# A change to a kernel

A Trainium2 kernel in raw Bass. Each change is traced through the code before it is run; then its result is given, and at the end why.

## The inputs

The reference program's inputs, by name, type and shape:

~~~text
x: float32 [2, 1024, 256]
ctx_1024: float32 [2, 154, 256]
g_xattn: float32 [4]
g_ffn: float32 [4]
L0_xattn_Wq: float32 [256, 256]
L0_xattn_Wk: float32 [256, 256]
L0_xattn_Wv: float32 [256, 256]
L0_xattn_gru_wih: float32 [768, 256]
L0_xattn_gru_whh: float32 [768, 256]
L0_xattn_gru_bih: float32 [768]
L0_xattn_gru_bhh: float32 [768]
L0_xattn_slot_norm_w: float32 [256]
L0_xattn_input_norm_w: float32 [256]
L0_ffn_packed_weight: int32 [16384]
L0_ffn_weight_scale: float32 [1]
L0_ffn_bias: float32 [256]
L1_xattn_wq: float32 [256, 256]
L1_xattn_bq: float32 [256]
L1_xattn_wk: float32 [256, 256]
L1_xattn_bk: float32 [256]
L1_xattn_wv: float32 [256, 256]
L1_xattn_bv: float32 [256]
L1_xattn_wo: float32 [256, 256]
L1_xattn_bo: float32 [256]
L1_ffn_weight: float32 [256, 256]
L1_ffn_aux_weight1: float32 [256, 256]
L1_ffn_aux_weight2: float32 [256, 256]
L1_ffn_bias: float32 [256]
L2_xattn_Wq: float32 [256, 256]
L2_xattn_bq: float32 [256]
L2_xattn_Wk: float32 [256, 256]
L2_xattn_bk: float32 [256]
L2_xattn_Wv: float32 [256, 256]
L2_xattn_bv: float32 [256]
L2_xattn_Wo: float32 [256, 256]
L2_xattn_bo: float32 [256]
L2_ffn_Wr: float32 [8, 256]
L2_ffn_br: float32 [8]
L2_ffn_W1: float32 [8, 1024, 256]
L2_ffn_b1: float32 [8, 1024]
L2_ffn_W2: float32 [8, 256, 1024]
L2_ffn_b2: float32 [8, 256]
L3_xattn_Wq: float32 [256, 256]
L3_xattn_bq: float32 [256]
L3_xattn_Wk: float32 [256, 256]
L3_xattn_bk: float32 [256]
L3_xattn_Wv: float32 [256, 256]
L3_xattn_bv: float32 [256]
L3_ffn_router_w: float32 [32, 256]
L3_ffn_router_bias: float32 [32]
L3_ffn_gate_w: float32 [32, 128, 256]
L3_ffn_up_w: float32 [32, 128, 256]
L3_ffn_down_w: float32 [32, 256, 128]
L3_ffn_sgate_w: float32 [512, 256]
L3_ffn_sup_w: float32 [512, 256]
L3_ffn_sdown_w: float32 [256, 512]
~~~

## The kernel

This version passes the check below. Parts that the changes do not touch are left out, as marked.

~~~python
import itertools
from contextlib import ExitStack
import concourse.bass as bass
from concourse import mybir
F32 = mybir.dt.float32
BF16 = mybir.dt.bfloat16
I32 = mybir.dt.int32
U32 = mybir.dt.uint32
ALU = mybir.AluOpType
ACT = mybir.ActivationFunctionType
AX = mybir.AxisListType
P = 128
B, S, D, M = 2, 1024, 256, 154
C = D // P
T = B * S // P
GT = 4
GN = GT * P
# ... lines 18 to 25 left out
E4, K4, F4 = 32, 4, 128
NT4 = K4 * T + E4
NQ = NT4 // 4
REGION = T
SPARE = E4 * REGION
EX = 12
DX = D + EX
# ... lines 33 to 39 stand in the diff
NEWTON = 3
class Chain:
    def __init__(self, eng, sem, per_turn=0, turn=0):
        self.eng, self.sem, self.n = eng, sem, 0
        self.base, self.per_turn = turn * per_turn, per_turn
    def step(self, ins):
        ins.then_inc(self.sem, 1)
        self.n += 1
# ... lines 48 to 53 left out
        self.sem, self.base, n = sem, {}, 0
# ... lines 55 to 57 left out
    def at(self, stage, n):
        return self.sem, self.base[stage] + n
class Alternate:
    def __init__(self, even, odd):
        self.series = even, odd
    def of(self, stage):
        return self.series[stage % 2].sem
    def at(self, stage, n):
        return self.series[stage % 2].at(stage, n)
def weight(ap):
    return ap.rearrange("(c p) n -> p c n", p=P)
def build(nc, d, out, last_stage):
    ctx = ExitStack()
    with ctx:
        def sb(name, shape, dt=F32):
            return ctx.enter_context(nc.sbuf_tensor(name, shape, dt))
        def sem(name):
            return ctx.enter_context(nc.semaphore(name))
        def series(name, totals):
            return Series(sem(name), totals)
        psum = ctx.enter_context(nc.psum_tensor("psum", [P, 8, 512], F32))
        bank = [psum[:, i] for i in range(8)]
        x_tok = sb("x_tok", [P, T, D])
        ident = sb("ident", [P, P])
# ... lines 82 to 84 left out
        arena = sb("arena", [P, 32768])
        used = [0]
# ... lines 87 to 92 left out
        xn = sb("xn", [P, G, GT, DX])
# ... lines 94 to 144 left out
        used[0] = 0
# ... lines 146 to 172 left out
        scale_ln = sb("scale_ln", [P, G, GT])
        pidx = sb("pidx", [P, 2], I32)
        pcol = sb("pcol", [P, 1])
        side = sb("side", [P, 4608])
# ... lines 177 to 184 stand in the diff
        yout = side[:, 3592:4104].rearrange("p (u n) -> p u n", u=2)
# ... lines 186 to 195 stand in the diff
        kpT6 = carve(C * BM).rearrange("p (c n) -> p c n", c=C)
        kq6 = carve(C * BM).rearrange("p (c n) -> p c n", c=C)
        bias6 = carve(BM)
        bq6 = carve(C * P).rearrange("p (c n) -> p c n", c=C)
        vals6 = carve(B * D).rearrange("p (b n) -> p b n", b=B)
        vals6R = carve(B * D).rearrange("p (b n) -> p b n", b=B)
        sc6 = carve(2 * GT * M).rearrange("p (u t m) -> p u t m", u=2, t=GT)
# ... lines 203 to 212 stand in the diff
        wr7 = side[:, 4224:4224 + C * E4].rearrange("p (c n) -> p c n", c=C)
        br7 = side[:, 4288:4288 + E4]
# ... lines 215 to 230 stand in the diff
        iota_e = sb("iota_e", [P, 32])
        iota_n = sb("iota_n", [P, 96])
        zeros = sb("zeros", [P, DX])
        route = {}
        for s_, E_, K_, NT_, region in ((5, E2, 1, NT2, xq[:].rearrange("p u n -> p (u n)").bitcast(F32)),
                                      (7, E4, K4, NT4, arena[:, TAIL:TAIL + 2172])):
            at = [0]
            def part(cols, dt=F32):
                r = region[:, at[0]:at[0] + cols]
                at[0] += cols
                return r if dt is F32 else r.bitcast(dt)
            TT = T if s_ == 5 else GT
            route[s_] = dict(
                E=E_, K=K_, NT=NT_,
# ... lines 245 to 247 left out
                index_f=part(TT * K_).rearrange("p (t k) -> p t k", k=K_),
                hot=part(TT * K_ * E_ // 2, BF16).rearrange("p (t k e) -> p t k e", t=TT, k=K_),
                any_hot=part(TT * E_ // 2, BF16).rearrange("p (t e) -> p t e", t=TT),
                earlier=part((T + 1) * E_ // 2, BF16).rearrange("p (t e) -> p t e", t=T + 1),
                place=part(TT * E_).rearrange("p (t e) -> p t e", t=TT),
                picked=(part(T * E_).rearrange("p (t e) -> p t e", t=T) if s_ == 5 else
                        part(GT * 2 * E4).rearrange("p (t k e) -> p t k e", t=GT, k=2)),
                slot=part(T * K_).rearrange("p (t k) -> p t k", k=K_),
                slot_i=part(T * K_, I32).rearrange("p (t k) -> p t k", k=K_),
# ... lines 257 to 263 stand in the diff
                route[5] |= dict(start=part(2 * E_))
            else:
                route[7] |= dict(share=part(GT * K_).rearrange("p (t k) -> p t k", k=K_), total=part(GT),
                                 gap_b=part(P // 2, BF16), rowid=part(NT_), unused_row=part(NT_), first_row=part(NT_, I32))
            assert at[0] <= region.shape[1], at[0]
        SLOTS = 2 * G
        ZEROINGS = 1 + (SPARE + 1 + 63) // 64
        r7 = route[7]
# ... lines 272 to 295 left out
        def slot(n):
            count = iter(range(16))
# ... lines 298 to 303 left out
            def ahead(*op):
# ... lines 305 to 387 left out
        cvec_ready = series("cvec_ready", {l: 1 for l in range(2)})
# ... lines 389 to 393 left out
        rows_summed = sem("rows_summed")
        ln_ready = {s: sem(f"ln_ready{s}") for s in (3, 4, 6, 7)}
        route_consts = sem("route_consts")
# ... lines 397 to 402 stand in the diff
        count_done, tiles_ready, start_done, passed_ready, expert_done, expert_ready = (
# ... lines 404 to 418 stand in the diff
         qgate_ready, qhid_ready, qhidT_ready, w7_loaded) = (
            sem(k) for k in ("shares_shifted", "shares_exp", "shared_hid", "shared_done", "shared_added", "shared_down",
# ... lines 421 to 427 stand in the diff
        scored6, scores_read6, max_ready6, exp_ready6, turned6, main_copied6, rest_copied6, pv_done6 = (
            sem(k) for k in ("scored6", "scores_read6", "max_ready6", "exp_ready6", "turned6", "main_copied6",
                             "rest_copied6", "pv_done6"))
# ... lines 431 to 433 left out
        xn_ready = Alternate(series("xn_ready_even", {s: G for s in (0, 2, 4, 6)}), series("xn_ready_odd", {s: G for s in (1, 3, 5, 7)}))
        turned = series("turned", {0: G * C, 1: G * C, 5: G * C, 6: 2 * G * C})
        xnT_ready = series("xnT_ready", {0: G * C, 1: G * C, 5: G * C, 6: 2 * G * C})
# ... lines 437 to 456 left out
        gate_done = {k: sem(f"gate_{k}_done") for k in ("hn", "r", "z", "xn")}
        gate_read = {k: sem(f"gate_{k}_read") for k in ("hn", "r", "z", "xn")}
# ... lines 459 to 466 left out
        def route_constants_gpsimd(pool):
            pool.memset(zeros[:], 0.0).then_inc(route_consts, 1)
            pool.memset(ones_bf[:], 1.0).then_inc(route_consts, 1)
# ... lines 470 to 529 left out
        def hot_vector(dve, ch, g):
# ... lines 531 to 533 left out
                dve.memset(r["earlier"][:, 0], 0.0).then_inc(earlier_ready.sem, 1)
            dve.wait_ge(*logits_done.at(7, g + 1))
            dve.tensor_tensor(r["logits"], logit_bank.rearrange("p (t e) -> p t e", t=GT),
                              br7.unsqueeze(1).broadcast_to([P, GT, E4]), ALU.add).then_inc(logits_read.sem, 1)
# ... lines 538 to 563 left out
                dve.tensor_tensor(r["earlier"][:, n + 1], r["earlier"][:, n], r["any_hot"][:, t],
                                  ALU.add).then_inc(earlier_ready.sem, 1)
# ... lines 566 to 590 left out
        def tiles_vector(dve, ch):
# ... lines 592 to 596 left out
            ch.step(dve.tensor_copy(r["count"][0:E4, 0:1], r["count_i"][0:E4, 1:2]))
            ch.settle()
            ch.step(dve.tensor_scalar(r["count"][0:E4, 2:3], r["count"][0:E4, 0:1], -1.0, float(REGION), ALU.mult, ALU.add))
            ch.settle()
            ch.step(dve.tensor_scalar(r["gap_b"][0:E4], ones[0:E4], r["count"][0:E4, 2:3], None, ALU.mult))
            dve.tensor_scalar(r["tiles_b"][0:E4], ones[0:E4], r["count"][0:E4, 0:1], None, ALU.mult).then_inc(tiles_ready.sem, 1)
# ... lines 603 to 605 left out
            ch.step(dve.tensor_copy(r["count"][0:E4, 1:2], bank[4][0:E4, 128:129]))
            ch.settle()
            dve.tensor_scalar(r["passed"][0:E4], iota_n[0:E4, 0:NT4], r["count"][0:E4, 1:2], None,
                              ALU.is_ge).then_inc(passed_ready.sem, 1)
        def rows_vector(dve, ch):
# ... lines 611 to 621 left out
            ch.step(dve.tensor_copy(r["expert"][0:1, 0:NQ], quad[:, :, 0]))
            ch.settle()
            dve.tensor_scalar(rowid, rowid, pcol[:], None, ALU.add).then_inc(expert_ready.sem, 1)
        def route_tensor(pe, s, wr, wr_loaded, free):
            r = route[s]
            E = r["E"]
# ... lines 628 to 640 left out
            pe.wait_ge(*earlier_ready.at(s, T))
            pe.wait_ge(*hot_ready.at(s, G))
            for n in range(T):
                dst = bank[4][:, n * E:(n + 1) * E]
                ins = pe.matmul(dst, before[:], r["any_hot"][:, n], start=True, stop=(n == 0))
                if n:
                    ins = pe.matmul(dst, ones_bf[:], r["earlier"][:, n], start=False, stop=True)
            ins.then_inc(ranks_done.sem, 1)
            pe.matmul(bank[5][0:E, 0:1], r["earlier"][:, T], ones_bf[:, 0:1], start=True, stop=True).then_inc(count_done.sem, 1)
            pe.wait_ge(*tiles_ready.at(s, 1))
            pe.matmul(bank[6][:, 0:E], r["tiles_b"][0:E], upto[0:E, 0, 0:E], start=True, stop=True)
# ... lines 652 to 658 stand in the diff
                if g >= 2:
                    act.wait_ge(*logits_done.at(s, g - 1))
                copy_turned(act, s, g, place(s, g))
        def route_vector(dve, ch, s, br):
            r = route[s]
            E, K, NT = r["E"], r["K"], r["NT"]
            dve.wait_ge(route_consts, 7)
            for g in range(G):
                ts_ = slice(g * GT, (g + 1) * GT)
                dve.wait_ge(*logits_done.at(s, g + 1))
                dve.tensor_tensor(r["logits"][:, ts_], bank[2 + g % 2][:, 0:GT * E].rearrange("p (t e) -> p t e", t=GT),
                                  br.unsqueeze(1).broadcast_to([P, GT, E]), ALU.add).then_inc(logits_read.sem, 1)
# ... lines 671 to 692 left out
                        ins = dve.tensor_tensor(r["earlier"][:, n + 1], r["earlier"][:, n], r["any_hot"][:, n], ALU.add)
                    else:
                        ins = dve.tensor_copy(r["earlier"][:, 1], r["any_hot"][:, 0])
                    ins.then_inc(earlier_ready.sem, 1)
            dve.wait_ge(*count_done.at(s, 1))
            ch.step(dve.tensor_scalar(r["count_i"][0:E, 0:1], bank[5][0:E, 0:1], P - 1.0, None, ALU.add))
            ch.settle()
            ch.step(dve.tensor_scalar(r["count_i"][0:E, 1:2], r["count_i"][0:E, 0:1], 7, None, ALU.arith_shift_right))
            ch.settle()
            ch.step(dve.tensor_copy(r["count"][0:E, 0:1], r["count_i"][0:E, 1:2]))
            ch.settle()
            dve.tensor_scalar(r["tiles_b"][0:E], ones[0:E], r["count"][0:E, 0:1], None, ALU.mult).then_inc(tiles_ready.sem, 1)
            dve.wait_ge(*start_done.at(s, 1))
# ... lines 706 to 712 stand in the diff
                                             bank[4][:, 0:T * E].rearrange("p (t e) -> p t e", t=T), ALU.mult, ALU.add))
            ch.settle()
            for k in range(K):
                ch.step(dve.tensor_tensor(r["picked"], r["hot"][:, :, k], r["place"], ALU.mult))
# ... lines 717 to 726 left out
            dve.tensor_copy(r["expert"][0:1], r["expert_f"][0:1]).then_inc(expert_ready.sem, 1)
        def scatter_gpsimd(pool):
# ... lines 729 to 731 left out
            for n in range(T):
                pool.indirect_dma_start(xs5, bass.IndirectOffsetOnAxis(route[5]["slot_i"][:, n, 0:1].bitcast(U32), 0),
                                        xn[:, n // GT, n % GT, 0:D5], None).then_inc(scattered.sem, 16)
        def scatter7_gpsimd(pool, g):
            pool.wait_ge(*slots_ready.at(7, g + 1))
            for t in range(GT):
                n = g * GT + t
                for k in range(K4):
                    pool.indirect_dma_start(xs7, bass.IndirectOffsetOnAxis(r7["slot_i"][:, n, k:k + 1].bitcast(U32), 0),
                                            xn[:, g, t], None).then_inc(scattered.sem, 16)
                if t < GT - 1:
                    pool.wait_ge(*scattered.at(7, 16 * K4 * (n + 1)))
# ... lines 744 to 775 left out
        def share_scalar(act, g):
            act.wait_ge(shares_shifted, g + 1)
            act.activation(route[7]["share"], route[7]["share"], ACT.Exp).then_inc(shares_exp, 1)
# ... lines 779 to 781 left out
        def shared_gate_vector(dve, ch, k):
# ... lines 783 to 789 left out
            dve.scalar_tensor_tensor(hshared[:, h], tanh_s[:, k % 2], 0.5, up, ALU.mult, ALU.mult).then_inc(shared_hid, 1)
        def shared_add_vector(dve, g):
            for half in range(2):
                dve.wait_ge(shared_down, 2 * g + half + 1)
                t0 = g * GT + 2 * half
                xs = x_tok[:, t0:t0 + 2].rearrange("p t d -> p (t d)")
                dve.scalar_tensor_tensor(xs, bank[6 + half], gain(7), xs, ALU.mult, ALU.add).then_inc(shared_added, 1)
# ... lines 797 to 802 left out
        def quads_sync(sp):
            def load(q, u):
                for t in range(4):
                    row = sp.value_load(first_row[0:1, bass.ds(4 * q + t, 1)], min_val=0, max_val=SPARE * P)
                    sp.dma_start(qin[:, u, t], xs7[bass.ds(row, P), :]).then_inc(in_loaded[u].sem, 16)
            sp.wait_ge(*expert_ready.at(7, 1))
            sp.wait_ge(*scattered.at(7, T * K4 * 16))
# ... lines 810 to 812 left out
            sp.dma_start(DW[:, 24:32], d["down"][24 * F4:32 * F4].rearrange("(e p) n -> p e n", p=P)).then_inc(w7_loaded, 16)
            def step(q, u):
                sp.wait_ge(*in_turned.at(7, 2 * (q + 1)))
                sp.wait_ge(selected7, q + 1)
                load(q + 2, u)
# ... lines 818 to 820 left out
            for u in range(2):
                sp.wait_ge(*sent[u].at(7, NQ // 2 * 64))
# ... lines 823 to 826 left out
        def quads_tensor(pe):
# ... lines 828 to 831 left out
            def turn_in(u, turn):
                pe.wait_ge(*in_loaded[u].at(7, 64 * turn + 64))
                for c in range(C):
                    for t in range(4):
                        ins = pe.transpose(bank[c][:, t * P:(t + 1) * P], qin[:, u, t, c * P:(c + 1) * P], ident[:])
                    ins.then_inc(in_turned.sem, 1)
            def hidden(q, u, experts):
                pe.wait_ge(*inT_ready.at(7, 2 * q + 2))
                for t, e in enumerate(experts):
# ... lines 841 to 847 stand in the diff
                pe.wait_ge(qhid_ready, q + 1)
                for t in range(4):
                    ins = pe.transpose(bank[4][:, t * P:(t + 1) * P], qhid[:, u, t], ident[:])
                ins.then_inc(hidden_turned.sem, 1)
            def output(q, u, experts, first=False):
                if not first:
                    pe.wait_ge(*out_ready.at(7, q))
                pe.wait_ge(qhidT_ready, q + 1)
                for t, e in enumerate(experts):
                    ins = pe.matmul(bank[6 + t // 2][:, (t % 2) * D:(t % 2 + 1) * D], qhidT[:, u, t * P:(t + 1) * P],
                                    arena[:, bass.ds(e * D + DOWN0, D)], start=True, stop=True)
                ins.then_inc(out_done.sem, 1)
            def step(q, now):
                u = q % 2
                ahead = experts_of(q + 1)
                hidden(q + 1, 1 - u, ahead)
                turn_in(u, q // 2 + 1)
                output(q, u, now, q == 0)
                turn_hidden(q + 1, 1 - u)
                return ahead
# ... lines 868 to 870 left out
            now = experts_of(0)
# ... lines 872 to 875 left out
            for q in range(NQ - 2):
                now = step(q, now)
            ahead = experts_of(NQ - 1)
# ... lines 879 to 882 left out
        def quads_scalar(act):
            def copy_in(q, u):
                for c in range(C):
                    act.wait_ge(*in_turned.at(7, 2 * q + c + 1))
                    act.activation(qinT[:, u, c], bank[c], ACT.Copy).then_inc(inT_ready.sem, 1)
            def tanh_gate(q, u):
                act.wait_ge(*hidden_done.at(7, q + 1))
                gate = psum[:, 2:4].rearrange("p b (t w n) -> p (b t) w n", t=2, w=2)[:, :, 0]
                act.activation(qtanh[:, u], gate, ACT.Tanh, scale=0.5).then_inc(qtanh_ready, 1)
            def copy_hidden(q, u):
                act.wait_ge(*hidden_turned.at(7, q + 1))
                act.activation(qhidT[:, u], bank[4], ACT.Copy).then_inc(qhidT_ready, 1)
# ... lines 895 to 905 left out
        def quads_vector(dve):
            up = psum[:, 2:4].rearrange("p b (t w n) -> p (b t) w n", t=2, w=2)[:, :, 1]
            gate = psum[:, 2:4].rearrange("p b (t w n) -> p (b t) w n", t=2, w=2)[:, :, 0]
            def hidden(q, u):
                dve.wait_ge(qtanh_ready, q + 1)
                dve.scalar_tensor_tensor(qtanh[:, u], qtanh[:, u], 1.0, gate, ALU.add, ALU.mult).then_inc(qgate_ready, 1)
                dve.wait_ge(qgate_ready, q + 1)
                dve.scalar_tensor_tensor(qhid[:, u], qtanh[:, u], 0.5, up, ALU.mult, ALU.mult).then_inc(qhid_ready, 1)
            def select(q, u, turn):
                dve.wait_ge(*in_loaded[u].at(7, 64 * turn + 64))
                extras = qin[:, u, :, D:]
                four = slice(4 * q, 4 * q + 4) if isinstance(q, int) else bass.ds(q * 4, 4)
                dve.tensor_tensor(mine[:, u], extras[:, :, 0:K4], rowid[:, four].unsqueeze(2).broadcast_to([P, 4, K4]), ALU.is_equal).then_inc(chosen_ready, 1)
                dve.wait_ge(*chosen.at(7, 4 * q + 1))
                dve.tensor_tensor(picked7[:, u], extras[:, :, K4:].rearrange("p t (w k) -> p t w k", w=2),
                                  mine[:, u].unsqueeze(2).broadcast_to([P, 4, 2, K4]), ALU.mult).then_inc(chosen_ready, 1)
                dve.wait_ge(*chosen.at(7, 4 * q + 2))
                dve.tensor_reduce(weight_row[:, u], picked7[:, u], AX.X, ALU.add).then_inc(chosen_ready, 1)
                dve.wait_ge(*chosen.at(7, 4 * q + 3))
                dve.scalar_tensor_tensor(no_token[:, u], weight_row[:, u, :, 1], 0.0, unused_row[:, four], ALU.is_equal,
                                         ALU.mult).then_inc(chosen_ready, 1)
                dve.wait_ge(*chosen.at(7, 4 * q + 4))
                dve.sem_inc(selected7, 1)
            def copy_out(q, u):
                dve.wait_ge(selected7, q + 1)
                dve.tensor_tensor(row_i[:, u], no_token[:, u], weight_row[:, u, :, 1], ALU.add)
                dve.wait_ge(*out_done.at(7, q + 1))
                for t in range(4):
                    ins = dve.tensor_scalar(qout[:, u, t * D:(t + 1) * D], bank[6 + t // 2][:, (t % 2) * D:(t % 2 + 1) * D],
                                            weight_row[:, u, t, 0:1], None, ALU.mult)
                ins.then_inc(out_ready.sem, 1)
# ... lines 937 to 946 left out
            for j in range(1, NQ // 2 - 1):
                hidden(2 * j + 1, 1)
                dve.wait_ge(*sent[0].at(7, 64 * j))
# ... lines 950 to 952 left out
                dve.wait_ge(*sent[1].at(7, 64 * j))
# ... lines 954 to 956 left out
            for u in range(2):
                dve.wait_ge(*sent[u].at(7, 64 * (NQ // 2 - 1)))
                copy_out(NQ - 2 + u, u)
        def scatter_out_gpsimd(pool):
            for q in range(NQ):
                u = q % 2
                pool.wait_ge(*out_ready.at(7, q + 1))
                for t in range(4):
                    pool.indirect_dma_start(ys7, bass.IndirectOffsetOnAxis(row_i[:, u, t:t + 1].bitcast(U32), 0),
                                            qout[:, u, t * D:(t + 1) * D], None).then_inc(sent[u].sem, 16)
        def combine7_vector(dve, ch):
            dve.wait_ge(shared_added, 2 * G)
            ch.settle()
            for g in range(G):
                dve.wait_ge(*gathered_in[g].at(7, 16))
                xs = x_tok[:, g * GT:(g + 1) * GT]
                for k in range(K4):
                    ins = dve.tensor_tensor(xs, xs, gathered7[:, g * GT:(g + 1) * GT, k], ALU.add)
                    if k < K4 - 1:
# ... lines 976 to 984 stand in the diff
            def step(q, u):
# ... lines 986 to 997 stand in the diff
        def expert_tiles_tensor(pe):
            ex = route[5]["expert"]
            def turn_in(u, turn):
                pe.wait_ge(*in_loaded[u].at(5, 16 * turn + 16))
# ... lines 1002 to 1053 stand in the diff
            def copy_in(i, u):
                act.wait_ge(*in_turned.at(5, i + 1))
                act.activation(xinT[:, u], bank[0][:, 0:C * P], ACT.Copy).then_inc(inT_ready.sem, 1)
            def rectify(i, u):
# ... lines 1058 to 1081 stand in the diff
                    dve.wait_ge(*out_ready.at(5, i - 1))
                dve.wait_ge(*in_loaded[u].at(5, 16 * turn + 16))
                dve.scalar_tensor_tensor(token_row5[:, u:u + 1], xin[:, u, D:D + 1], rowid5[:, one], xin[:, u, D + 1:D + 2],
                                         ALU.is_equal, ALU.mult).then_inc(chosen.sem, 1)
                dve.wait_ge(*chosen.at(5, i + 1))
                dve.scalar_tensor_tensor(no_token5[:, u:u + 1], token_row5[:, u:u + 1], 0.0, unused_row5[:, one],
                                         ALU.is_equal, ALU.mult).then_inc(selected5, 1)
            def copy_out(i, u):
                dve.wait_ge(selected5, i + 1)
                dve.tensor_tensor(row_i5[:, u:u + 1], token_row5[:, u:u + 1], no_token5[:, u:u + 1], ALU.add)
                e = dve.value_load(ex[0:1, bass.ds(i, 1)], min_val=0, max_val=E2 - 1)
                dve.wait_ge(*out_done.at(5, i + 1))
                dve.tensor_tensor(yout[:, u], bank[6 + u][:, 0:D], b2row[:, bass.ds(e * D, D)], ALU.add).then_inc(out_ready.sem, 1)
            dve.wait_ge(w5_loaded, 4 * 16)
# ... lines 1096 to 1125 stand in the diff
                pool.wait_ge(*out_ready.at(5, i + 1))
                pool.indirect_dma_start(ys5, bass.IndirectOffsetOnAxis(row_i5[:, u:u + 1].bitcast(U32), 0), yout[:, u],
                                        None).then_inc(sent[u].sem, 16)
        def combine_parts(dve, ch, g):
# ... lines 1130 to 1136 left out
        def single_context_tensor(pe):
            pe.wait_ge(max_found, 3)
            pe.wait_ge(*inT_ready.at(5, NT2))
            pe.wait_ge(*out_ready.at(5, NT2))
            pe.transpose(bank[0][0:3, 0:P], max6[:, 0:3], ident[:]).then_inc(max_turned, 1)
# ... lines 1142 to 1175 left out
        def single_context_vector(dve, ch):
# ... lines 1177 to 1185 left out
            dve.tensor_scalar(max6[0:3, 4:7], ident[0:3, 0:3], max6[0:3, 3:4], None, ALU.mult).then_inc(max_diag, 1)
# ... lines 1187 to 1306 left out
        def single_vector(dve, ch):
            def scores(g):
# ... lines 1309 to 1311 left out
                for half in range(2):
                    dve.wait_ge(scored6, 2 * g + half + 1)
# ... lines 1314 to 1507 left out
        def shift_parts_gpsimd(pool, n):
            u = n % 2
            part = lambda k: neg_bf.rearrange("p t (j q) -> p t j q", j=4)[:, :, :, 4 * k:4 * k + 4]
# ... lines 1511 to 1515 left out
            pool.tensor_copy(part(0), neg[:, u]).then_inc(neg_split, 1)
            pool.wait_ge(neg_split, 5 * n + 1)
            pool.tensor_tensor(neg_left[:, 0], neg[:, u], part(0), ALU.subtract).then_inc(neg_split, 1)
            pool.wait_ge(neg_split, 5 * n + 2)
            pool.tensor_copy(part(1), neg_left[:, 0]).then_inc(neg_split, 1)
            pool.wait_ge(neg_split, 5 * n + 3)
            pool.tensor_tensor(neg_left[:, 1], neg_left[:, 0], part(1), ALU.subtract).then_inc(neg_split, 1)
            pool.wait_ge(neg_split, 5 * n + 4)
            pool.tensor_copy(part(2), neg_left[:, 1]).then_inc(neg_split, 1)
# ... lines 1525 to 1531 left out
        def context_slots_tensor(pe):
# ... lines 1533 to 1553 left out
            half = 3 * D // 2
# ... lines 1555 to 1573 left out
        def slot_iterations_tensor(pe):
# ... lines 1575 to 1589 left out
            def turn(it):
# ... lines 1591 to 1595 left out
                for q in range(G):
# ... lines 1597 to 1600 left out
                    elif q == 2:
# ... lines 1602 to 1604 left out
                        pe.wait_ge(gate_read["xn"], it * 8 + 8)
# ... lines 1606 to 1635 left out
                def input_part(q, o):
# ... lines 1637 to 1641 left out
                    if j >= 1:
                        pe.wait_ge(gate_read["xn"], it * 8 + 8 + j)
# ... lines 1644 to 1648 left out
                    for gate, k in enumerate(("r", "z", "xn")):
                        cols = slice(gate * D + o * P, gate * D + (o + 1) * P)
                        gate_block(k, cols, [vWs[:, b]], [e_main[:, b, n0:n0 + GN]], False, True).then_inc(gate_done[k], 1)
# ... lines 1652 to 1760 left out
        def mha_tensor(pe):
            def fill(op):
                r = ring[op]
                if r >= 2:
                    by = emptied_by[r - 2]
                    pe.wait_ge(ring_emptied[by], emptied_by[:r - 1].count(by))
# ... lines 1767 to 1902 left out
        def context_slots_scalar(act):
# ... lines 1904 to 1918 left out
            half = 3 * D // 2
# ... lines 1920 to 1928 left out
        def slot_iterations_scalar(act):
            act.wait_ge(c_rms, 4)
            def turn(it):
# ... lines 1932 to 1949 left out
                def candidate(q, o):
                    j = 2 * q + o
                    act.wait_ge(gate_read["xn"], it * 8 + 8 + j + 1)
# ... lines 1953 to 1969 left out
        def ternary_scalar(act):
            for g in range(G):
                if g >= 2:
                    act.wait_ge(*project_ready.at(1, g - 1))
                for c in range(C):
                    act.wait_ge(*turned.at(1, g * C + c + 1))
                    act.activation(qT[:, g % 2, c, 0:GN], bank[c].bitcast(BF16)[:, 0:GN], ACT.Copy).then_inc(xnT_ready.sem, 1)
# ... lines 1977 to 2035 left out
        def mha_scalar(act):
# ... lines 2037 to 2046 left out
            def shift(n):
                src = filled(("shift", n))
                act.activation(negT[:, n % 2], src.bitcast(BF16)[:, 0:GN], ACT.Copy).then_inc(ring_emptied["scalar"], 1)
# ... lines 2050 to 2097 left out
        def slot_iterations_vector(dve):
            steps = sem("slot_steps")
            def turn(it):
# ... lines 2101 to 2155 left out
                def argument(q, o):
# ... lines 2157 to 2160 left out
                    dve.wait_ge(gate_done["xn"], it * 8 + j + 1)
                    dve.tensor_tensor(cand[:, o], bank[7][:], gate_u[:, o], ALU.add).then_inc(gate_read["xn"], 1)
                def new_slots(q, o):
# ... lines 2164 to 2167 left out
                    dve.wait_ge(gate_done["xn"], it * 8 + 2 * q + 2)
# ... lines 2169 to 2367 left out
        def _(sp):
# ... lines 2369 to 2373 left out
            for k, name in enumerate(("wq0", "wk0", "wv0")):
                sp.dma_start(wqkv0[:, k], weight(d[name])).then_inc(w0_loaded, 16)
            sp.dma_start(wih, weight(d["wih"])).then_inc(w0_loaded, 16)
            sp.dma_start(whh, weight(d["whh"])).then_inc(w0_loaded, 16)
            sp.dma_start(vec0[:, 0:8], d["vec0"].rearrange("p (v c) -> p v c", c=C)).then_inc(w0_loaded, 16)
            sp.dma_start(packed[:], weight(d["packed"])).then_inc(w1_loaded, 16)
# ... lines 2380 to 2382 left out
            for k, name in enumerate(("tri_wT", "tri_a1T", "tri_a2")):
                sp.dma_start(wtri[:, k], weight(d[name])).then_inc(w3_loaded, 16)
            if last_stage >= 5:
                sp.wait_ge(route_consts, 1)
                sp.dma_start(xs5.rearrange("(t p) d -> p t d", p=P),
                             zeros[:, 0:D5].unsqueeze(1).broadcast_to([P, NT2, D5])).then_inc(zeroed, 16)
# ... lines 2389 to 2392 left out
            if last_stage >= 2:
                sp.wait_ge(*x_done.at(0, G))
                for l in range(2):
                    for k, name in enumerate(("wq", "wk", "wv", "wo")):
                        sp.dma_start(wmha[:, l, k], weight(d[f"{name}{l + 1}"])).then_inc(wmha_loaded[l], 16)
                    sp.dma_start(vmha[:, l], d[f"vec{l + 1}"].rearrange("p (v c) -> p v c", c=C)).then_inc(wmha_loaded[l], 16)
            if last_stage >= 5:
# ... lines 2400 to 2402 left out
                sp.dma_start(b1col, d["b1"]).then_inc(w5_loaded, 16)
                sp.dma_start(wr5, weight(d["wr5"])).then_inc(w5_loaded, 16)
                sp.dma_start(wr7, weight(d["wr7"])).then_inc(wr7_loaded, 16)
# ... lines 2406 to 2412 stand in the diff
                sp.wait_ge(*out_done.at(5, NT2))
                for k, name in enumerate(("wk6", "wv6", "wq6")):
                    sp.dma_start(w6[:, k], weight(d[name])).then_inc(w6_loaded, 16)
                sp.dma_start(vec6, d["vec6"].rearrange("p (v c) -> p v c", c=C)).then_inc(w6_loaded, 16)
                combined5_sync(sp)
            if last_stage >= 7:
                sp.wait_ge(*x_done.at(5, G))
                sp.dma_start(sgate, weight(d["sgate"])).then_inc(ws_loaded, 16)
                sp.dma_start(sup, weight(d["sup"])).then_inc(ws_loaded, 16)
                sp.dma_start(sdown, weight(d["sdown"])).then_inc(ws_loaded, 16)
                for k in range(4):
                    sp.dma_start(GU[:, 8 * k:8 * k + 8].rearrange("p e c n -> p (e c) n"),
                                 d["gate_up"][8 * k * D:8 * (k + 1) * D].rearrange("(e p) n -> p e n", p=P)).then_inc(w7_loaded, 16)
                    if k < 3:
                        sp.dma_start(DW[:, 8 * k:8 * k + 8],
                                     d["down"][8 * k * F4:8 * (k + 1) * F4].rearrange("(e p) n -> p e n", p=P)).then_inc(w7_loaded, 16)
# ... lines 2429 to 2435 left out
        def _(pool):
# ... lines 2437 to 2446 left out
            pool.tensor_copy(ident_bf[:], ident[:]).then_inc(consts_made, 1)
# ... lines 2448 to 2472 left out
            if last_stage >= 7:
                pool.iota(xn[:].rearrange("p g t d -> p (g t) d")[:, :, D + 2 * K4:], [[K4 * P, T], [1, K4]], base=1,
                          channel_multiplier=K4, allow_small_or_imprecise_dtypes=True).then_inc(rowid_made, 1)
# ... lines 2476 to 2482 left out
        def _(pe):
# ... lines 2484 to 2501 left out
            if last_stage >= 7:
                quads_tensor(pe)
                pe.wait_ge(*out_ready.at(7, NQ))
# ... lines 2505 to 2557 left out
def kernel(**inputs):
# ... lines 2559 to 2563 left out
    T_ = lambda w: np.ascontiguousarray(w.T)
# ... lines 2565 to 2573 left out
    lay |= {
        "packed": T_(a["L0_ffn_packed_weight"].reshape(D // 4, D)),
        "wscale": a["L0_ffn_weight_scale"], "row1": a["L0_ffn_bias"],
        "row2": a["L1_xattn_bo"], "row4": a["L2_xattn_bo"], "row6": a["L3_xattn_bv"], "row3": a["L1_ffn_bias"],
        "tri_wT": T_(a["L1_ffn_weight"]), "tri_a1T": T_(a["L1_ffn_aux_weight1"]), "tri_a2": a["L1_ffn_aux_weight2"],
        "wq1": a["L1_xattn_wq"], "wk1": a["L1_xattn_wk"], "wv1": a["L1_xattn_wv"], "wo1": a["L1_xattn_wo"],
        "wq2": T_(a["L2_xattn_Wq"]), "wk2": T_(a["L2_xattn_Wk"]), "wv2": T_(a["L2_xattn_Wv"]), "wo2": T_(a["L2_xattn_Wo"]),
        "vec1": columns(a["L1_xattn_bq"], a["L1_xattn_bk"], a["L1_xattn_bv"], a["L1_xattn_bv"]),
# ... lines 2582 to 2588 stand in the diff
    }
    lay |= {
        "wk6": a["L3_xattn_Wk"], "wv6": a["L3_xattn_Wv"], "wq6": T_(a["L3_xattn_Wq"]),
        "vec6": columns(a["L3_xattn_bq"], a["L3_xattn_bk"]),
    }
    lay |= {
        "gate_up": np.concatenate([a["L3_ffn_gate_w"].transpose(0, 2, 1), a["L3_ffn_up_w"].transpose(0, 2, 1)], 2).reshape(E4 * D, 2 * F4),
        "down": a["L3_ffn_down_w"].transpose(0, 2, 1).reshape(E4 * F4, D),
# ... lines 2597 to 2606 left out
~~~

## The check

Each version is built for the chip and then run in the instruction-level simulator with its race detector on. The run must end, and the outputs must be finite and agree with the reference within bounds. A version can fail by a data race, a semaphore race, a deadlock, NaN or inf, wrong values, a read of memory that it has not written, or a refusal by the build. The simulator fills memory that was never written with NaN and refuses most reads of bytes that still belong to an earlier tile.

## Change 1, to the kernel above

~~~diff
--- before.py
+++ after.py
@@ -33,7 +33,7 @@
 D5 = D + 4
 FS = K4 * F4
 E2, F2 = 8, 1024
-NT2 = T + E2
+NT2 = T + E2 - 1
 ROUND = 1.5 * 2 ** 23
 LN_EPS, RMS_EPS = 1e-5, 1e-6
 RSQRT_MAGIC = 0x5F3759DF
@@ -177,8 +177,8 @@
         wtri = side[:, 0:3 * C * D].rearrange("p (w c n) -> p w c n", w=3, c=C)
         wtri12 = side[:, 1536:2560].rearrange("p (w c n) -> p w c n", w=2, c=C)
         tri_out = side[:, 2560:4608].rearrange("p (u n) -> p u n", u=2)
-        W1 = arena[:, 0:E2 * C * F2].rearrange("p (e n) -> p e n", e=E2)
-        W2 = arena[:, E2 * C * F2:].rearrange("p (e n) -> p e n", e=E2)
+        W1 = arena[:, 8192:8192 + 2 * C * F2].rearrange("p (u n) -> p u n", u=2)
+        W2 = arena[:, 16384:].rearrange("p (e n) -> p e n", e=E2)
         b2row = side[:, 0:E2 * D]
         xin = side[:, 2560:2560 + 2 * D5].rearrange("p (u n) -> p u n", u=2)
         xinT = side[:, 3080:3592].rearrange("p (u n) -> p u n", u=2)
@@ -186,10 +186,9 @@
         b1col = side[:, 4104:4104 + E2 * F2 // P]
         wr5 = side[:, 4168:4168 + C * E2].rearrange("p (c n) -> p c n", c=C)
         br5 = side[:, 4184:4184 + E2]
-        hpre = xn[:].rearrange("p g t d -> p (g t d)")[:, 0:2048].rearrange("p (u n) -> p u n", u=2)
         hact = xn[:].rearrange("p g t d -> p (g t d)")[:, 2048:4096].rearrange("p (u n) -> p u n", u=2)
         gathered5 = side[:, 0:T * D].rearrange("p (k d) -> p k d", d=D)
-        used[0] = 24576
+        used[0] = 0
         w6 = carve(3 * C * D).rearrange("p (w c n) -> p w c n", w=3, c=C)
         vec6 = carve(2 * C).rearrange("p (v c) -> p v c", c=C)
         max6 = carve(16)
@@ -203,10 +202,9 @@
         probs6T = carve(2 * GN).rearrange("p (u n) -> p u n", u=2)
         probs6R = carve(2 * GN).rearrange("p (u n) -> p u n", u=2)
         col6 = carve(2 * 4 * GT).rearrange("p (u k t) -> p u k t", u=2, k=4)
-        GU = arena[:, 0:E4 * C * 2 * F4].rearrange("p (e c n) -> p e c n", e=E4, c=C)
-        DOWN0 = E4 * C * 2 * F4
+        GU0, DOWN0, TAIL = 16384, 8192, 0
+        GU = arena[:, GU0:GU0 + E4 * C * 2 * F4].rearrange("p (e c n) -> p e c n", e=E4, c=C)
         DW = arena[:, DOWN0:DOWN0 + E4 * D].rearrange("p (e n) -> p e n", e=E4)
-        TAIL = DOWN0 + E4 * D
         sgate = side[:, 0:C * FS].rearrange("p (c n) -> p c n", c=C)
         sup = side[:, C * FS:2 * C * FS].rearrange("p (c n) -> p c n", c=C)
         sdown = side[:, 2 * C * FS:2 * C * FS + FS // P * D].rearrange("p (h n) -> p h n", n=D)
@@ -215,16 +213,16 @@
         tanh_s = sc6[:].rearrange("p u t m -> p u (t m)")[:, :, 0:GN]
         xnT7 = [xq[:].rearrange("p u n -> p (u n)").bitcast(F32).rearrange("p (c n) -> p c n", c=C)] + [
             region.rearrange("p (c n) -> p c n", c=C)
-            for region in (arena[:, TAIL - 2048:TAIL - 1024], arena[:, TAIL - 1024:TAIL], side[:, 3200:4224])]
-        hshared = arena[:, 30184:30184 + 2048].rearrange("p (h n) -> p h n", n=GN)
+            for region in (arena[:, GU0 - 2048:GU0 - 1024], arena[:, GU0 - 1024:GU0], side[:, 3200:4224])]
+        hshared = arena[:, 5608:5608 + 2048].rearrange("p (h n) -> p h n", n=GN)
         xn_flat = xn[:].rearrange("p g t d -> p (g t d)")
         qin = xn_flat[:, 0:8 * DX].rearrange("p (u t d) -> p u t d", u=2, t=4)
         qinT = xn_flat[:, 8 * DX:8 * DX + 2048].rearrange("p (u c n) -> p u c n", u=2, c=C)
         qout = xnT[:].rearrange("p u c n -> p (u c n)").rearrange("p (u n) -> p u n", u=2)
-        qtanh = arena[:, 28672:29696].rearrange("p (u t n) -> p u t n", u=2, t=4)
-        qhid = arena[:, 29696:30720].rearrange("p (u t n) -> p u t n", u=2, t=4)
-        qhidT = arena[:, 30720:31744].rearrange("p (u n) -> p u n", u=2)
-        gathered7 = arena[:, 0:T * K4 * D].rearrange("p (t k d) -> p t k d", t=T, k=K4)
+        qtanh = arena[:, 4096:5120].rearrange("p (u t n) -> p u t n", u=2, t=4)
+        qhid = arena[:, 5120:6144].rearrange("p (u t n) -> p u t n", u=2, t=4)
+        qhidT = arena[:, 6144:7168].rearrange("p (u n) -> p u n", u=2)
+        gathered7 = arena[:, GU0:GU0 + T * K4 * D].rearrange("p (t k d) -> p t k d", t=T, k=K4)
         before = sb("before", [P, P], BF16)
         upto = sb("upto", [P, 2, 32], BF16)
         ones_bf = sb("ones_bf", [P, P], BF16)
@@ -257,7 +255,7 @@
                 count=part(4),
                 count_i=part(2, I32),
                 tiles_b=part(P // 2, BF16),
-                passed=part(NT_ // 2, BF16),
+                passed=part((NT_ + 1) // 2, BF16),
                 expert=part(NT_, I32) if s_ == 7 else sb(f"expert{s_}", [1, NT_], I32)[:],
                 expert_f=part(NT_) if s_ == 7 else sb(f"expert_f{s_}", [1, NT_])[:])
             if s_ == 5:
@@ -397,6 +395,7 @@
         zeroed = sem("zeroed")
         w5_loaded = sem("w5_loaded")
         expert5_loaded = sem("expert5_loaded")
+        w1_tile = [sem(f"w1_tile{u}") for u in range(2)]
         logits_done, logits_read, hot_ready = (series(k, {s: G for s in (5, 7)}) for k in ("logits_done", "logits_read", "hot_ready"))
         earlier_ready = series("earlier_ready", {5: T, 7: T + 1})
         ranks_done, slots_ready = (series(k, {5: 1, 7: G}) for k in ("ranks_done", "slots_ready"))
@@ -404,15 +403,16 @@
             series(k, {s: 1 for s in (5, 7)}) for k in (
                 "count_done", "tiles_ready", "start_done", "passed_ready", "expert_done", "expert_ready"))
         scattered = series("scattered", {5: 16 * T, 7: 16 * T * 4})
-        in_loaded = [series(f"in_loaded{u}", {5: 8 * NT2, 7: 32 * NQ}) for u in range(2)]
+        in_loaded = [series(f"in_loaded{u}", {5: 16 * ((NT2 + 1 - u) // 2), 7: 32 * NQ}) for u in range(2)]
         rowid_made = sem("rowid_made")
         selected5, selected7 = sem("selected5"), sem("selected7")
         chosen = series("chosen_ready", {5: NT2, 7: 4 * NQ})
         chosen_ready = chosen.sem
         in_turned, inT_ready = (series(k, {5: NT2, 7: 2 * NQ}) for k in ("in_turned", "inT_ready"))
-        hidden_done, out_done, out_ready = (series(k, {5: NT2, 7: NQ}) for k in ("hidden_done", "out_done", "out_ready"))
-        hidden_turned = series("hidden_turned", {5: 2 * NT2, 7: NQ})
-        hpre_copied, h_act = sem("hpre_copied"), sem("h_act")
+        hidden_done = series("hidden_done", {5: 2 * NT2, 7: NQ})
+        out_done, out_ready = (series(k, {5: NT2, 7: NQ}) for k in ("out_done", "out_ready"))
+        hidden_turned = series("hidden_turned", {7: NQ})
+        h_act = sem("h_act")
         extras5_ready, rowid5_made = (sem(k) for k in ("extras5_ready", "rowid5_made"))
         gathered_in = [series(f"gathered_in{g}", {s: 16 for s in (5, 7)}) for g in range(G)]
         (shares_shifted, shares_exp, shared_hid, shared_done, shared_added, shared_down, shared_tanh, qtanh_ready,
@@ -421,7 +421,7 @@
                              "shared_tanh", "qtanh_ready", "qgate_ready", "qhid_ready", "qhidT_ready", "w7_loaded"))
         ws_loaded = sem("ws_loaded")
         wr7_loaded = sem("wr7_loaded")
-        sent = [series(f"sent{u}", {5: 16 * NT2 // 2, 7: 16 * 4 * NQ // 2}) for u in range(2)]
+        sent = [series(f"sent{u}", {5: 16 * ((NT2 + 1 - u) // 2), 7: 16 * 4 * NQ // 2}) for u in range(2)]
         w6_loaded, max_found, max_turned, max_diag, max_spread, w6_rounded, kp_done, kp_ready, ctx6_done, ctx6_ready = (
             sem(k) for k in ("w6_loaded", "max_found", "max_turned", "max_diag", "max_spread", "w6_rounded", "kp_done",
                              "kp_ready", "ctx6_done", "ctx6_ready"))
@@ -652,7 +652,7 @@
             pe.matmul(bank[6][0:E, E:E + 1], upto[0:E, 1, 0:E], r["tiles_b"][0:E, 0:1], start=True,
                       stop=True).then_inc(start_done.sem, 1)
             pe.wait_ge(*passed_ready.at(s, 1))
-            pe.matmul(bank[7][0:1, 0:r["NT"]], ones_bf[0:E, 0:1], r["passed"][0:E], start=True,
+            pe.matmul(bank[7][0:1, 0:r["NT"]], ones_bf[0:E, 0:1], r["passed"][0:E, 0:r["NT"]], start=True,
                       stop=True).then_inc(expert_done.sem, 1)
         def route_scalar(act, s):
             for g in range(G):
@@ -706,7 +706,7 @@
             ch.step(dve.tensor_copy(r["start"][:, 0:E], bank[6][:, 0:E]))
             ch.step(dve.tensor_copy(r["count"][0:E, 1:2], bank[6][0:E, E:E + 1]))
             ch.settle()
-            dve.tensor_scalar(r["passed"][0:E], iota_n[0:E, 0:NT], r["count"][0:E, 1:2], None,
+            dve.tensor_scalar(r["passed"][0:E, 0:NT], iota_n[0:E, 0:NT], r["count"][0:E, 1:2], None,
                               ALU.is_ge).then_inc(passed_ready.sem, 1)
             dve.wait_ge(*ranks_done.at(s, 1))
             ch.step(dve.scalar_tensor_tensor(r["place"], r["start"][:, 0:E].unsqueeze(1).broadcast_to([P, T, E]), float(P),
@@ -841,7 +841,7 @@
                     for c in range(C):
                         ins = pe.matmul(bank[2 + t // 2][:, (t % 2) * 2 * F4:(t % 2 + 1) * 2 * F4],
                                         qinT[:, u, c, t * P:(t + 1) * P],
-                                        arena[:, bass.ds(e * (C * 2 * F4) + c * 2 * F4, 2 * F4)],
+                                        arena[:, bass.ds(e * (C * 2 * F4) + (GU0 + c * 2 * F4), 2 * F4)],
                                         start=(c == 0), stop=(c == C - 1))
                 ins.then_inc(hidden_done.sem, 1)
             def turn_hidden(q, u):
@@ -976,9 +976,17 @@
                         ch.step(ins)
                         ch.settle()
                 ins.then_inc(x_done.of(7), 1)
+        def hidden_bank(u, half):
+            return bank[2 + 2 * u + half]
         def expert_tiles_sync(sp):
             def load(i, u):
                 sp.dma_start(xin[:, u], xs5[bass.ds(i * P, P), :]).then_inc(in_loaded[u].sem, 16)
+            def load_weight(i, u):
+                e = sp.value_load(route[5]["expert"][0:1, bass.ds(i, 1)], min_val=0, max_val=E2 - 1)
+                sp.dma_start(W1[:, u], d["W1"][bass.ds(e * P, P), :]).then_inc(w1_tile[u], 16)
+            sp.wait_ge(*expert_ready.at(5, 1))
+            load_weight(0, 0)
+            load_weight(1, 1)
             sp.wait_ge(*scattered.at(5, T * 16))
             load(0, 0)
             load(1, 1)
@@ -986,12 +994,15 @@
                 sp.wait_ge(*in_turned.at(5, q + 1))
                 sp.wait_ge(selected5, q + 1)
                 load(q + 2, u)
-            with sp.Fori(0, NT2 // 2 - 1) as j:
+                sp.wait_ge(*hidden_done.at(5, 2 * q + 2))
+                load_weight(q + 2, u)
+            with sp.Fori(0, (NT2 - 3) // 2) as j:
                 step(2 * j, 0)
                 step(2 * j + 1, 1)
+            step(NT2 - 3, 0)
         def combined5_sync(sp):
             for u in range(2):
-                sp.wait_ge(*sent[u].at(5, NT2 // 2 * 16))
+                sp.wait_ge(*sent[u].at(5, 16 * ((NT2 + 1 - u) // 2)))
             for g in range(G):
                 sp.dma_start(gathered5[:, g * GT:(g + 1) * GT],
                              ys5[1 + g * GN:1 + (g + 1) * GN].rearrange("(t p) d -> p t d", p=P)).then_inc(gathered_in[g].sem, 16)
@@ -1002,52 +1013,46 @@
                 for c in range(C):
                     ins = pe.transpose(bank[0][:, c * P:(c + 1) * P], xin[:, u, c * P:(c + 1) * P], ident[:])
                 ins.then_inc(in_turned.sem, 1)
-            def hidden(i, u, e):
+            def hidden(i, u, turn):
                 pe.wait_ge(*inT_ready.at(5, i + 1))
-                for h in range(2):
+                pe.wait_ge(w1_tile[u], 16 * turn + 16)
+                for k in range(8):
                     for c in range(C):
-                        ins = pe.matmul(bank[2 + h], xinT[:, u, c * P:(c + 1) * P],
-                                        W1[:, e, c * F2 + h * 512:c * F2 + h * 512 + 512] if isinstance(e, int) else
-                                        arena[:, bass.ds(e * (C * F2) + (c * F2 + h * 512), 512)],
-                                        start=(c == 0), stop=(c == C - 1))
-                ins.then_inc(hidden_done.sem, 1)
-            def turn_hidden(i, u):
-                pe.wait_ge(hpre_copied, i + 1)
-                for k in range(8):
-                    ins = pe.transpose(bank[4 + k // 4][:, k % 4 * P:(k % 4 + 1) * P], hpre[:, u, k * P:(k + 1) * P], ident[:])
+                        ins = pe.matmul(hidden_bank(u, k // 4)[:, k % 4 * P:(k % 4 + 1) * P],
+                                        W1[:, u, c * F2 + k * P:c * F2 + (k + 1) * P],
+                                        xinT[:, u, c * P:(c + 1) * P], start=(c == 0), stop=(c == C - 1))
                     if k % 4 == 3:
-                        ins.then_inc(hidden_turned.sem, 1)
+                        ins.then_inc(hidden_done.sem, 1)
             def output(i, u, e):
                 pe.wait_ge(h_act, (i + 1) * 2)
+                if not isinstance(i, int) or i >= 2:
+                    pe.wait_ge(*out_ready.at(5, i - 1))
                 for k in range(8):
                     ins = pe.matmul(bank[6 + u][:, 0:D], hact[:, u, k * P:(k + 1) * P],
-                                    arena[:, bass.ds(e * (8 * D) + (E2 * C * F2 + k * D), D)], start=(k == 0), stop=(k == 7))
+                                    arena[:, bass.ds(e * (8 * D) + (16384 + k * D), D)], start=(k == 0), stop=(k == 7))
                 ins.then_inc(out_done.sem, 1)
             def expert_of(i):
                 return pe.value_load(ex[0:1, bass.ds(i, 1)], min_val=0, max_val=E2 - 1)
             pe.wait_ge(*expert_ready.at(5, 1))
             pe.wait_ge(*logits_read.at(5, G))
             pe.wait_ge(*slots_ready.at(5, 1))
-            pe.wait_ge(expert5_loaded, 2 * E2 * 16)
+            pe.wait_ge(expert5_loaded, E2 * 16)
             def step(i, u, turn):
-                now, ahead = expert_of(i), expert_of(i + 1)
-                hidden(i + 1, 1 - u, ahead)
+                hidden(i + 1, 1 - u, turn - 1 + u)
                 turn_in(u, turn)
-                output(i, u, now)
-                turn_hidden(i + 1, 1 - u)
+                output(i, u, expert_of(i))
             turn_in(0, 0)
-            hidden(0, 0, expert_of(0))
+            hidden(0, 0, 0)
             turn_in(1, 0)
-            turn_hidden(0, 0)
             step(0, 0, 1)
-            with pe.Fori(0, NT2 // 2 - 2) as j:
+            step(1, 1, 1)
+            step(2, 0, 2)
+            with pe.Fori(1, (NT2 - 3) // 2) as j:
                 step(2 * j + 1, 1, j + 1)
                 step(2 * j + 2, 0, j + 2)
-            step(NT2 - 3, 1, NT2 // 2 - 1)
-            hidden(NT2 - 1, 1, expert_of(NT2 - 1))
-            output(NT2 - 2, 0, expert_of(NT2 - 2))
-            turn_hidden(NT2 - 1, 1)
-            output(NT2 - 1, 1, expert_of(NT2 - 1))
+            hidden(NT2 - 1, 0, NT2 // 2)
+            output(NT2 - 2, 1, expert_of(NT2 - 2))
+            output(NT2 - 1, 0, expert_of(NT2 - 1))
         def expert_tiles_scalar(act):
             ex = route[5]["expert"]
             act.wait_ge(*expert_ready.at(5, 1))
@@ -1058,24 +1063,23 @@
                 e = act.value_load(ex[0:1, bass.ds(i, 1)], min_val=0, max_val=E2 - 1)
                 for k in range(8):
                     if k % 4 == 0:
-                        act.wait_ge(*hidden_turned.at(5, 2 * i + k // 4 + 1))
-                    ins = act.activation(hact[:, u, k * P:(k + 1) * P], bank[4 + k // 4][:, k % 4 * P:(k % 4 + 1) * P],
+                        act.wait_ge(*hidden_done.at(5, 2 * i + k // 4 + 1))
+                    ins = act.activation(hact[:, u, k * P:(k + 1) * P], hidden_bank(u, k // 4)[:, k % 4 * P:(k % 4 + 1) * P],
                                          ACT.Relu, bias=b1col[:, bass.ds(e * 8 + k, 1)])
                     if k % 4 == 3:
                         ins.then_inc(h_act, 1)
             copy_in(0, 0)
             copy_in(1, 1)
             rectify(0, 0)
-            with act.Fori(0, NT2 // 2 - 1) as j:
+            with act.Fori(0, (NT2 - 3) // 2) as j:
                 for u in range(2):
                     copy_in(2 * j + u + 2, u)
                     rectify(2 * j + u + 1, 1 - u)
-            rectify(NT2 - 1, 1)
+            copy_in(NT2 - 1, 0)
+            rectify(NT2 - 2, 1)
+            rectify(NT2 - 1, 0)
         def expert_tiles_vector(dve):
             ex = route[5]["expert"]
-            def copy_hidden(i, u):
-                dve.wait_ge(*hidden_done.at(5, i + 1))
-                dve.tensor_copy(hpre[:, u], psum[:, 2:4].rearrange("p b n -> p (b n)")).then_inc(hpre_copied, 1)
             def select(i, u, turn):
                 one = slice(i, i + 1) if isinstance(i, int) else bass.ds(i, 1)
                 if not isinstance(turn, int) or turn:
@@ -1096,30 +1100,27 @@
             dve.wait_ge(*expert_ready.at(5, 1))
             dve.wait_ge(*scattered.at(5, T * 16))
             def steps(j):
-                copy_hidden(2 * j + 1, 1)
                 dve.wait_ge(*sent[0].at(5, 16 * j))
                 copy_out(2 * j, 0)
                 select(2 * j + 2, 0, j + 1)
-                copy_hidden(2 * j + 2, 0)
                 dve.wait_ge(*sent[1].at(5, 16 * j))
                 copy_out(2 * j + 1, 1)
                 select(2 * j + 3, 1, j + 1)
             dve.wait_ge(rowid5_made, 2)
             select(0, 0, 0)
             select(1, 1, 0)
-            copy_hidden(0, 0)
-            copy_hidden(1, 1)
             copy_out(0, 0)
             select(2, 0, 1)
-            copy_hidden(2, 0)
             copy_out(1, 1)
             select(3, 1, 1)
-            with dve.Fori(1, NT2 // 2 - 1) as j:
+            with dve.Fori(1, (NT2 - 3) // 2) as j:
                 steps(j)
-            copy_hidden(NT2 - 1, 1)
-            for u in range(2):
-                dve.wait_ge(*sent[u].at(5, 16 * (NT2 // 2 - 1)))
-                copy_out(NT2 - 2 + u, u)
+            for i in range(NT2 - 3, NT2):
+                u, turn = i % 2, i // 2
+                dve.wait_ge(*sent[u].at(5, 16 * turn))
+                copy_out(i, u)
+                if i + 2 < NT2:
+                    select(i + 2, u, turn + 1)
         def scatter_out5_gpsimd(pool):
             for i in range(NT2):
                 u = i % 2
@@ -2406,7 +2407,6 @@
                 sp.dma_start(br7, d["br7"].partition_broadcast(P)).then_inc(wr7_loaded, 16)
                 sp.wait_ge(*x_done.at(4, G))
                 for e in range(E2):
-                    sp.dma_start(W1[:, e].rearrange("p (c n) -> p c n", c=C), weight(d["W1"][e * D:(e + 1) * D])).then_inc(expert5_loaded, 16)
                     sp.dma_start(W2[:, e].rearrange("p (k n) -> p k n", n=D), weight(d["W2"][e * F2:(e + 1) * F2])).then_inc(expert5_loaded, 16)
                 expert_tiles_sync(sp)
             if last_stage >= 6:
@@ -2582,7 +2582,7 @@
         "vec2": columns(a["L2_xattn_bq"], a["L2_xattn_bk"], a["L2_xattn_bv"], a["L2_xattn_bv"]),
     }
     lay |= {
-        "W1": T_(a["L2_ffn_W1"].reshape(E2 * F2, D)).reshape(D, E2, F2).transpose(1, 0, 2).reshape(E2 * D, F2),
+        "W1": T_(a["L2_ffn_W1"].reshape(E2 * F2, D)).reshape(C, P, E2, F2).transpose(2, 1, 0, 3).reshape(E2 * P, C * F2),
         "W2": a["L2_ffn_W2"].transpose(0, 2, 1).reshape(E2 * F2, D),
         "b1": T_(a["L2_ffn_b1"].reshape(-1, P)), "b2": a["L2_ffn_b2"].reshape(-1),
         "wr5": T_(a["L2_ffn_Wr"]), "br5": a["L2_ffn_br"],
~~~

### Trace

1. The hunks in order.
 - NT2 goes from 24 to 23.
 - W1 becomes two streaming slots at arena 8192, and W2 is at 16384.
 - `hpre` goes, and the stage 6 carve restarts at 0.
 - GU0=16384, DOWN0=8192 and TAIL=0; xnT7, hshared, qtanh, qhid, qhidT and gathered7 move.
 - `passed` is rounded up.
 - New `w1_tile`; new totals for `in_loaded`, `sent`, `hidden_done` and `hidden_turned`; `hpre_copied` is dropped.
 - `passed` is sliced to NT in its matmul and its compare.
 - The quads' gate/up offset gains GU0.
 - The SP, PE, ACT and DVE expert loops are rewritten, with hidden outputs in banks 2 to 5.
 - The W1 preload is removed and the W1 host layout changes.

2. Are 23 tiles enough? T = 2·1024/128 = 16, so there are 2048 tokens. Eight experts each round up to 128 rows, so the sum is at most (2048 + 8·127)/128 = 23.94, an integer no larger than 23. Slots stay below 23·128.

3. Arena map in stage 5. W1 is 2·2·1024 = 4096 columns, 8192 to 12288. W2 is 8·2048 = 16384 columns, 16384 to 32768. The PE offset `e * (8 * D) + (16384 + k * D)` matches. The W1 loads follow `sp.wait_ge(*x_done.at(4, G))` on SP, the same gate that guarded the old preload.

4. Stage 6 carve: 1536+4+16+616+616+308+256+512+512+1232 = 5608, then 1024+1024+32 gives 7688, below 8192, so it stays clear of W1. Its w6 loads follow `out_done.at(5, NT2)`.

5. Stage 7 moves. The old TAIL was 24576, so 30184 becomes 5608 and 28672, 29696, 30720 become 4096, 5120, 6144, each shifted by 24576. GU spans 16384 to 32768 and DW 8192 to 16384. xnT7 takes 14336 to 16384, which is exactly DW experts 24 to 31, as the old TAIL-2048 was. gathered7 is 16·4·256 = 16384 columns, exactly GU. GU now falls on W2 and DW on W1; both loads come after `out_done.at(5, NT2)` and `x_done.at(5, G)` on SP, so PE has finished those reads.

6. `passed`: (23+1)//2 = 12 fp32 columns give 24 bf16. The compare writes `[0:E, 0:NT]` and the matmul reads the same 23. For stage 7, NT4 = 96 gives 48 as before, and its unsliced write covers exactly 96.

7. Is the W1 layout right? `reshape(C, P, E2, F2).transpose(2, 1, 0, 3)` gives rows e·128+p and columns c·F2+f. `d["W1"][bass.ds(e * P, P), :]` is [128, 2048], like W1[:, u]. The hidden matmul takes [d, f] as stationary and xinT [d, token] as moving, so the output is [f, token]. That is what the old transposes produced; the b1col column e·8+k is then a per-partition bias, and hact is the stationary operand of `output`. Two c-passes complete one 128-column block before the next starts; the Trainium skill (PSUM) says a start clears bits for the bank and not data, so finished blocks survive.

8. SP trips. After weights 0 and 1 and loads 0 and 1, the loop j=0..9 runs q=0..19, then step(20, 0) loads tile 22. Each `load_weight(q+2, u)` waits `hidden_done.at(5, 2*q+2)`, the second increment of hidden(q), so its slot has been read. That hidden waited `16*turn+16` on w1_tile[u], so one DMA per semaphore is in flight. The value_load follows `expert_ready`.

9. PE trips. hidden(0) uses turn 0. step(0,0,1) calls hidden(1,1,0) and turn_in tile 2. step(1,1,1) calls hidden(2,0,1) and tile 3. step(2,0,2) calls hidden(3,1,1) and tile 4. Loop j=1..9: step(2j+1) uses hidden(2j+2,0,j+1), and step(2j+2) uses hidden(2j+3,1,j+1). At j=9 these are tiles 20 and 21, with turn_in of 21 and 22. The tail runs hidden(22,0,11), output(21), output(22). All 23 are covered with correct turns.

10. Can hidden(i+2) overwrite banks that ACT still reads? It runs in step(i+1), after output(i) waited h_act 2(i+1), which is both halves of rectify(i). Half 0 is read from a different bank from the one PE fills for half 1. First use: logits banks 2 and 3 are closed by `logits_read`, banks 4 and 5 by `slots_ready` and the DVE order before it, and banks 6 and 7 by `expert_ready`.

11. Remaining reuse. bank[6+u] is closed by the added `out_ready.at(5, i - 1)` for i≥2. Bank 0: hidden(i+1) waits inT_ready i+2 before turn_in(i+2). hact and xinT: rectify(i+2) and copy_in(i+2) wait on PE increments that follow output(i) and hidden(i); the Trainium skill on TensorE says matmuls complete in program order.

12. ACT: copies 0 and 1, rectify 0; the loop ends with copy 21 and rectify 20; then copy 22, rectify 21 and 22. PE needs copy i+1 before hidden(i+1) and rectify i for output(i), which is this order.

13. DVE: selects 0 to 3 and copy_outs 0 and 1; loop j=1..9 copies 2..19 and selects up to 21; the tail copies 20, selects 22, then copies 21 and 22 with sent waits 160, 160, 176. At i=22, eleven even scatters (0..20) make 176. Totals 16·12 and 16·11 match `(NT2 + 1 - u) // 2`, so the stage 7 bases hold; hidden_done makes 46 = 2·23.

14. Deadlock? PE step(i) turns in tile i+2, needing selected5 i+1. select(i) follows copy_out(i-2), needing output(i-2), already issued. SP's preceding hidden_done wait asks for hidden(i-1), also earlier. No cycle.

15. What did the removed copy_hidden carry? DVE waits `w5_loaded, 4 * 16` before it, and ACT's read of b1col inherited that through hpre_copied. Is b1col now unordered? route_vector reads br5, loaded on the same semaphore, with only `logits_done` and route_consts waits, so the full w5_loaded must be waited upstream of PE's logits. The PE wait itself is in left-out lines; hidden_done from PE then carries it to ACT.

16. Forecast: every traced slot, bank and count closes. The riskiest new access is the W1 slot refill, closed by `sp.wait_ge(*hidden_done.at(5, 2 * q + 2))`. Next is ACT's b1col read, supported by the br5 argument. The version is expected to pass.

Verdict before the run: it passes the check (chance of passing: 82 in 100).

### Result

The version passed the check.

## Why change 1 passed

A near version failed with a data race:

~~~text
PsumBankConflict: PSUM bank conflict (core 0): PE WRITE(psum) and the earlier DVE READ(psum) both use PSUM bank 7, partitions 0-31, and nothing orders them: the earlier instruction is DVE instruction #1342 and engine PE is only synchronized with DVE instructions through #1340.
Prior Instruction I-12535 : DVE TensorTensor out=[dt.float32@side_set+3848:[[4608, 128], [1, 256]]] in=[dt.float32@psum_set+3584:[[4096, 128], [1, 256]], dt.float32@side_set:R[DVE_tmp_12540][[4608, 128], [1, 256]]] op=AluOpType.add  update:S[out_ready]++1
[cut]
~~~

From that version to this one:

~~~diff
--- before.py
+++ after.py
@@ -1026,4 +1026,6 @@
             def output(i, u, e):
                 pe.wait_ge(h_act, (i + 1) * 2)
+                if not isinstance(i, int) or i >= 2:
+                    pe.wait_ge(*out_ready.at(5, i - 1))
                 for k in range(8):
                     ins = pe.matmul(bank[6 + u][:, 0:D], hact[:, u, k * P:(k + 1) * P],
@@ -1044,5 +1046,7 @@
             turn_in(1, 0)
             step(0, 0, 1)
-            with pe.Fori(0, (NT2 - 3) // 2) as j:
+            step(1, 1, 1)
+            step(2, 0, 2)
+            with pe.Fori(1, (NT2 - 3) // 2) as j:
                 step(2 * j + 1, 1, j + 1)
                 step(2 * j + 2, 0, j + 2)
~~~

The weak place is bank reuse in `output`: `bank[6 + u]` is written for tile i while DVE's `copy_out(i-2)` may still read it. The old flow covered this because PE's `turn_hidden` waited on `hpre_copied`, and `copy_hidden(i)` followed `copy_out(i-2)` on DVE. The change removes that pair and adds `pe.wait_ge(*out_ready.at(5, i - 1))`, whose count means copies 0 to i-2 are done.

The near version lacks that wait. Its message names DVE #1342, output `side`+3848 (`yout[:, 1]`), input `psum`+3584 (bank 7): a `copy_out` with u=1.

Up to step 20 an indirect path still orders the pair. `turn_in` of tile i+2 needs SP's load, which waits `selected5` i+1, and `select(i)` waits `out_ready` i-1. The tail has no `turn_in` before `output(NT2 - 2, 1, ...)`. The last one, tile 22, proves only `select(20)`; `copy_out(19)` comes after it. "through #1340" fits that if the waits and the `value_load` in `copy_out` are not counted: 1340 the end of `select(20)`, 1341 the `row_i5` add, 1342 the bank read. So the pair is likely `output(21)` against `copy_out(19)`. The rule is the message's; the Trainium skill on PSUM says such a collision is an error on trn2. The chip was not run.

The trace in hindsight. The forecast was right. Step 11 decided it: it named `bank[6+u]` and the added `out_ready` wait, the very line the near version lacks. It did not see that tiles up to 20 are also ordered through `selected5`, so that the two tail outputs are what depend on the wait; step 14 held the pieces of that chain. Step 15 rested on left-out lines, an inferred wait on `w5_loaded` upstream of the logits; step 10's claims for `slots_ready` and `expert_ready` leaned on left-out lines too. The pass settles both for the simulator's race detector only.

To carry over. When a change removes a copy stage whose semaphore also ordered reuse of another PSUM bank, check each later write of that bank against its reader, and do the peeled tail separately, where indirect waits may have ended.
